# Graph message-passing layer followed by a mixture-of-experts feed-forward over 1250 nodes

A Trainium2 kernel in raw Bass, and a series of changes to it. Each change is traced through the code, then its result is given.

The kernel normalises ten chunks of 125 nodes, projects them into `node_tab`, and stores one record per edge in `edge_tab`. A loop over 46 halves of four 128-edge tiles then gathers records and node rows on gpsimd, builds filters on the tensor and scalar engines, forms messages on the vector engine, and sums them into `agg` through one-hot matmuls in PSUM. A second stage updates `x` chunk by chunk, normalises it again, computes gating logits, and runs 16 experts on gathered tokens. Buffers such as `region` and `shared` are carved anew for each stage. Each engine runs its own program, and only the semaphores order one engine's accesses against another's.

## The inputs

The reference program's inputs, by name, type and shape:

~~~text
x: float32 [1250, 512]
src: int32 [21250]
dst: int32 [21250]
edge_attr_20: float32 [21250, 20]
edge_attr_3: float32 [21250, 3]
edge_weight: float32 [21250]
L0_gnn_W_in2f_s: float32 [128, 128]
L0_gnn_W_in2f_v: float32 [128, 128]
L0_gnn_Wf1: float32 [20, 128]
L0_gnn_bf1: float32 [128]
L0_gnn_Wf2: float32 [128, 768]
L0_gnn_bf2: float32 [768]
L0_gnn_W1_s: float32 [256, 128]
L0_gnn_W1_v: float32 [256, 128]
L0_gnn_W2_s: float32 [128, 128]
L0_gnn_W2_v: float32 [128, 128]
L0_ffn_w_gating: float32 [512, 16]
L0_ffn_w1: float32 [16, 512, 256]
L0_ffn_w2: float32 [16, 256, 512]
~~~

## The kernel

This version passes the check below. Parts that the changes do not touch are left out, as marked.

~~~python
import concourse.bass as bass
from concourse import mybir
from contextlib import ExitStack
import numpy as np
F32 = mybir.dt.float32
BF16 = mybir.dt.bfloat16
I32 = mybir.dt.int32
U32 = mybir.dt.uint32
ALU = mybir.AluOpType
ACT = mybir.ActivationFunctionType
AX = mybir.AxisListType
N = 1250
E = 21250
D = 512
C = 128
NRBF = 20
P = 125
NC = N // P
EC = E // P
HALF = 4
PAIRS = (E + NC * 255) // 256
TILES = 2 * PAIRS
HALVES = TILES // HALF
PEEL = 6
LOOPS = (HALVES - PEEL) // 4
SLOTCOLS = (HALVES + 2) * HALF
REC = 26
R_W, R_U, R_DST, R_SRC = 20, 21, 24, 25
KS = 5
KS_ACT = 4
STEPS = EC // KS
NE = 16
CAP = min(N, N * 4 // NE)
SJ = 3
SP = CAP // SJ
RING = 4
HID = 256
LN2 = float(np.log(2.0))
EPS = 1e-5
# ... lines 40 to 42 left out
def wait_if(eng, sem, value):
    if isinstance(value, int) and value <= 0:
        return
    eng.wait_ge(sem, value)
def wait_apart(eng, sem, value, tick):
    if isinstance(value, int):
        wait_if(eng, sem, value)
    else:
        eng.wait_ge(sem, value)
        eng.sem_inc(tick)
def build(nc, x_in, src_in, dst_in, ea_in, ev_in, ew_in, win_s, win_v, wf1_in, bf1_in, wf2_in, bf2_in,
          w1s_in, w1v_in, w2s_in, w2v_in, wg_in, we1_in, we2_in, out):
    ctx = ExitStack()
    with ctx:
        def sb(name, shape, dt=F32):
            return ctx.enter_context(nc.sbuf_tensor(name, shape, dt))
        def sem(name):
            return ctx.enter_context(nc.semaphore(name))
        def carve(flat):
            used = [0]
            def piece(parts, shape, dt=F32):
                n = int(np.prod(shape))
                words = n if dt != BF16 else n // 2
                ap = flat[0:parts, used[0]:used[0] + words]
                used[0] += words
                assert used[0] <= flat.shape[1] and words * (1 if dt != BF16 else 2) == n
                if dt != F32:
                    ap = ap.bitcast(dt)
                names = "abcdef"[:len(shape)]
                if len(shape) > 1:
                    ap = ap.rearrange(f"p ({' '.join(names)}) -> p {' '.join(names)}",
                                      **dict(zip(names, shape)))
                return ap
            return piece
        node_tab = nc.dram_tensor("node_tab", [N, D], F32).ap()
        edge_tab = nc.dram_tensor("edge_tab", [E, REC], F32).ap()
        y_tab = nc.dram_tensor("y_tab", [N, D], F32).ap()
        expert_tab = nc.dram_tensor("expert_tab", [NE * CAP, D], F32).ap()
# ... lines 81 to 83 left out
        edge_w = sb("edge_w", [P, EC])
        part_i = sb("part_i", [128, 1], I32)
        part_f = sb("part_f", [128, 1])
        ident = sb("ident", [128, 128])
        tri = sb("tri", [P, P])
        ones = sb("ones", [P, P])
        ones3 = sb("ones3", [3, 128], BF16)
        win_s_sb = sb("win_s_sb", [C, C])
        win_v_sb = sb("win_v_sb", [C, C])
        wf1 = sb("wf1", [NRBF, C])
        bf1 = sb("bf1", [C, 1])
        wf2_raw = sb("wf2_raw", [C, 4 * C])
        wf2 = sb("wf2", [C, 4, C])
        bf2_raw = sb("bf2_raw", [3, 4 * C])
        bf2_rest = sb("bf2_rest", [3, 4 * C])
        bf2_parts = sb("bf2_parts", [3, 3, 4 * C], BF16)
        bf2_split = sb("bf2_split", [3, 4, C], BF16)
        w1_raw = sb("w1_raw", [C, 2, 2, C])
        w1 = sb("w1", [C, 2, 2, C])
        w2_raw = sb("w2_raw", [C, 2, C])
        w2 = sb("w2", [C, 2, C])
        wg = sb("wg", [C, 4, NE])
        we1 = sb("we1", [128, 2, 4, HID])
        we2 = sb("we2", [128, 2, 2, D])
        x = sb("x", [P, NC, D])
        stats = sb("stats", [P, NC, 6])
        ln_t = sb("ln_t", [P, 6, NC])
        rstd = sb("rstd", [P, NC])
        shift = sb("shift", [P, NC])
        xn = sb("xn", [P, 2, D])
        xT = sb("xT", [128, 2, 4 * P])
        tab_sb = sb("tab_sb", [P, 2, D])
        region = sb("region", [128, NC * 8 * C])
        agg = region[0:P, :].rearrange("p (c m) -> p c m", c=NC)
        o = 0
        ea = region[0:P, o:o + EC * NRBF].rearrange("p (k f) -> p k f", f=NRBF)
        o += EC * NRBF
        ge = region[0:P, o:o + (NC + 1) * EC].rearrange("p (b k) -> p b k", b=NC + 1)
        o += (NC + 1) * EC
        ind_flat = region[0:P, o:o + NC * EC]
        ind = ind_flat.rearrange("p (b k) -> p b k", b=NC)
        o += NC * EC
        incl_flat = region[0:P, o:o + NC * EC]
        incl = incl_flat.rearrange("p (b k) -> p b k", b=NC)
        assert o + NC * EC <= NC * 8 * C
        bin_reset = sb("bin_reset", [P, NC, EC])
        ev = sb("ev", [P, EC, 3])
        ew = sb("ew", [P, EC])
        src_i = sb("src_i", [P, EC], I32)
        dst_i = sb("dst_i", [P, EC], I32)
        srcf = sb("srcf", [P, EC])
        chunkf = sb("chunkf", [P, EC])
        lane_f = sb("lane_f", [P, EC])
        lane_neg = sb("lane_neg", [P, EC])
        tile_f = sb("tile_f", [P, EC])
        cnt = sb("cnt", [P, 8, NC])
        cnt_i = sb("cnt_i", [P, NC], I32)
        thr = sb("thr", [P, NC + 1])
        shared = sb("shared", [128, EC * (REC + 4 + 3) + KS * (128 + 2 * TILES) + 2 * KS_ACT * 128])
        early = carve(shared)
        rec_all = early(P, [EC, REC])
# ... lines 145 to 153 left out
        pair_f = sb("pair_f", [1, 2, PAIRS])
        pair_chunk = sb("pair_chunk", [1, PAIRS], I32)
        idx4 = sb("idx4", [128, 2, HALF], U32)
        rec = sb("rec", [128, 4, HALF, REC])
        rec_u = rec[:].bitcast(U32)
        rv = sb("rv", [128, 2, HALF])
        onehot = sb("onehot", [128, 8, P])
        loop = carve(shared)
        xg = loop(128, [8, 4, C])
        fT = sb("fT", [NRBF, HALF * 128])
        sp_t = sb("sp_t", [128, 3, 512])
        h = sb("h", [128, 2, 512])
        dot = sb("dot", [128, 3, C])
        msg = loop(128, [4, 9, C])
        chunks = carve(shared)
        aggc = chunks(P, [2, 8 * C])
        aT = chunks(C, [2, 8, P])
        sT = sb("sT", [C, 3, P])
        spT = sb("spT", [C, 2, P])
        vT = sb("vT", [C, 2, 3, P])
        late = carve(region)
        g = late(P, [10, NC, NE])
        gs = late(P, [16, NC])
# ... lines 177 to 195 left out
        ps = ctx.enter_context(nc.psum_tensor("ps", [128, 8, 512], F32))
# ... lines 197 to 213 left out
        s_xT = sem("s_xT")
        s_tabmm = sem("s_tabmm")
        s_tabsb = sem("s_tabsb")
        s_tabst = [sem(f"s_tabst{b}") for b in range(2)]
        s_wprep = sem("s_wprep")
        s_recf = sem("s_recf")
        s_recv = sem("s_recv")
        s_rect = sem("s_rect")
        s_reset = sem("s_reset")
        s_unit = sem("s_unit")
        s_rowtot = sem("s_rowtot")
        s_cntmm = sem("s_cntmm")
        s_slotoh = sem("s_slotoh")
        s_lane = sem("s_lane")
        s_labs = sem("s_labs")
        s_laneoh = sem("s_laneoh")
        s_invmm = sem("s_invmm")
        s_idx = sem("s_idx")
        s_agg0 = sem("s_agg0")
# ... lines 233 to 290 left out
        def halves(eng, step, last=None):
            for q in range(PEEL):
                step(q, q % 4, q // 4, q // 2)
            with eng.Fori(0, LOOPS) as i:
                for k in range(PEEL, PEEL + 4):
                    step(4 * i + k, k % 4, i + k // 4, 2 * i + k // 2)
        def twos(eng, count, step):
            for c in range(2):
                step(c, c, 0)
            with eng.Fori(1, count // 2) as i:
                for b in range(2):
                    step(2 * i + b, b, i)
        def ahead(eng, count, step):
            for c in range(2):
                step(c, c, 0, lambda k: True)
            with eng.Fori(1, count // 2 - 1) as i:
                for b in range(2):
                    step(2 * i + b, b, i, lambda k: True)
            for c in range(count - 2, count):
                step(c, c % 2, c // 2, lambda k, c=c: c + k < count)
        @block.sync
        def _(sp):
# ... lines 313 to 325 left out
            def store_tab(c, b, n):
                wait_apart(sp, s_tabsb, c + 1, s_sp_tick)
                sp.dma_start(node_tab[bass.ds(P * c, P), :], tab_sb[:, b, :]).then_inc(s_tabst[b], 16)
            twos(sp, NC, store_tab)
            sp.wait_ge(s_recf, 1)
            sp.wait_ge(s_recv, 1)
            sp.dma_start(edge_tab.rearrange("(p k) r -> p k r", k=EC), rec_all[:]).then_inc(s_rect, 16)
            def load_expert(e, b):
                sp.dma_start(we1[:, b, :, :].rearrange("p a h -> p (a h)").rearrange("p (a h) -> p a h", a=4),
                             we1_in[bass.ds(e, 1), :, :].rearrange("o (a p) h -> p (o a) h", p=128)).then_inc(s_we[b], 16)
                sp.dma_start(we2[:, b, :, :],
                             we2_in[bass.ds(e, 1), :, :].rearrange("o (a p) d -> p (o a) d", p=128)).then_inc(s_we[b], 16)
            load_expert(0, 0)
            load_expert(1, 1)
            def store_y(c, b, n):
                wait_apart(sp, s_yn, c + 1, s_sp_tick)
                sp.dma_start(y_tab[bass.ds(P * c, P), :], xn[:, b, :]).then_inc(s_yst[b], 16)
            twos(sp, NC, store_y)
            def expert(e, b, n):
                wait_apart(sp, s_yoa, 2 * e + 2, s_sp_tick)
                wait_apart(sp, s_yov, e + 1, s_sp_tick)
                sp.dma_start(expert_tab[bass.ds(CAP * e, CAP), :].rearrange("(j p) d -> p j d", p=SP),
                             yo[:, b, :, :]).then_inc(s_yost[b], 16)
            def expert_and_load(e, b, n):
                expert(e, b, n)
                load_expert(e + 2, b)
# ... lines 352 to 361 left out
            sp.wait_ge(s_outst, 16 * NC)
        @block.gpsimd
        def _(pool):
            nc.gpsimd.iota(iota_i[:], pattern=[[1, 256]], base=0, channel_multiplier=0).then_inc(s_pool_const, 1)
            nc.gpsimd.iota(edge_i[:], pattern=[[1, EC]], base=0, channel_multiplier=EC).then_inc(s_pool_const, 1)
            nc.gpsimd.iota(part_i[:], pattern=[[1, 1]], base=0, channel_multiplier=1).then_inc(s_pool_const, 1)
            nc.gpsimd.memset(ident[:], 0.0).then_inc(s_pool_const, 1)
            nc.gpsimd.memset(tri[:], 1.0).then_inc(s_pool_const, 1)
            nc.gpsimd.memset(ones[:], 1.0).then_inc(s_pool_const, 1)
            nc.gpsimd.memset(ones3[:], 1.0).then_inc(s_pool_const, 1)
            nc.gpsimd.memset(bin_reset[:], 1.0).then_inc(s_reset, 1)
            pool.wait_ge(s_reset, 1)
            nc.gpsimd.memset(bin_reset[:, :, 0:1], 0.0).then_inc(s_reset, 1)
            pool.wait_ge(s_pool_const, 7)
            nc.gpsimd.affine_select(out=ident[:], in_=ident[:], compare_op=ALU.not_equal, fill=1.0, base=0,
                                    pattern=[[-1, 128]], channel_multiplier=1).then_inc(s_pool_const, 1)
            nc.gpsimd.affine_select(out=tri[:], in_=tri[:], compare_op=ALU.is_gt, fill=0.0, base=0,
                                    pattern=[[1, P]], channel_multiplier=-1).then_inc(s_pool_const, 1)
            pc = [0]
            def link(ins):
                pc[0] += 1
                ins.then_inc(s_pool_step, 1)
                pool.wait_ge(s_pool_step, pc[0])
# ... lines 385 to 412 left out
            def gather_rec(q, m4, n4, n2):
                b = m4 % 2
                nc.gpsimd.tensor_copy(idx4[:, b, :], idx_all[:, bass.ds(HALF * q, HALF)]).then_inc(s_idx4, 1)
                wait_apart(pool, s_idx4, q + 1, s_pool_tick)
                wait_apart(pool, s_scat, HALF * (q - 3), s_pool_tick)
                for t in range(HALF):
                    nc.gpsimd.indirect_dma_start(
                        rec[:, m4, t, :], None, edge_tab,
                        bass.IndirectOffsetOnAxis(ap=idx4[:, b, t:t + 1], axis=0)).then_inc(s_recin[m4], 16)
            def gather_xg(q, m4, n4, n2):
                wait_apart(pool, s_recin[m4], 64 * (n4 + 1), s_pool_tick)
                for t in range(HALF):
                    slot = HALF * (m4 % 2) + t
                    wait_apart(pool, s_msgv, HALF * (q - 2) + t + 1, s_pool_tick)
                    nc.gpsimd.indirect_dma_start(
                        xg[:, slot, :, :].rearrange("p a c -> p (a c)"), None, node_tab,
                        bass.IndirectOffsetOnAxis(ap=rec_u[:, m4, t, R_DST:R_DST + 1], axis=0)
                    ).then_inc(s_xgin[m4 % 2], 16)
            def weights_of(q, m4, n4, n2):
                wait_apart(pool, s_onehot, HALF * (q - 1), s_pool_tick)
                nc.gpsimd.tensor_tensor(rv[:, m4 % 2, :], rec[:, m4, :, R_W],
                                        valid[:, bass.ds(HALF * q, HALF)], ALU.mult).then_inc(s_rv, 1)
            pool.wait_ge(s_idx, 1)
            pool.wait_ge(s_rect, 16)
# ... lines 437 to 442 left out
            def step(q, m4, n4, n2):
                gather_rec(q + 2, (m4 + 2) % 4, n4 + (m4 + 2) // 4, n2 + 1)
                gather_xg(q + 1, (m4 + 1) % 4, n4 + (m4 + 1) // 4, n2 + (m4 + 1) // 2 - m4 // 2)
                weights_of(q + 1, (m4 + 1) % 4, n4 + (m4 + 1) // 4, n2)
# ... lines 447 to 450 left out
            def copy_agg(j, b, n):
                if not isinstance(j, int) or j >= 2:
                    wait_apart(pool, s_aggT, j + 1, s_pool_tick)
                nc.gpsimd.tensor_copy(aggc[:, b, :], agg[:, bass.ds(j + 2, 1), :].rearrange("p o m -> p (o m)")).then_inc(s_aggc, 1)
            twos(pool, NC - 2, copy_agg)
            pool.wait_ge(s_eidx, 1)
            for b in range(2):
                pool.wait_ge(s_yst[b], 16 * (NC // 2))
            def gather_tokens(e, b, n):
                wait_apart(pool, s_xdT, 3 * (e - 1), s_pool_tick)
                nc.gpsimd.tensor_copy(eidx3[:, b, :], eidx[:, bass.ds(SJ * e, SJ)]).then_inc(s_e3, 1)
                wait_apart(pool, s_e3, e + 1, s_pool_tick)
                for j in range(SJ):
                    nc.gpsimd.indirect_dma_start(
                        xd[:, b, j, :], None, y_tab,
                        bass.IndirectOffsetOnAxis(ap=eidx3[:, b, j:j + 1], axis=0)).then_inc(s_xdin[b], 16)
            twos(pool, NE, gather_tokens)
            gather_tokens(NE, NE % 2, NE // 2)
# ... lines 469 to 472 left out
            for c in range(NC):
                wait_if(pool, s_out, c - RING + 1)
                for a in range(2):
                    nc.gpsimd.indirect_dma_start(
                        yg[:, c % RING, a, :], None, expert_tab,
                        bass.IndirectOffsetOnAxis(ap=cslot[:, a, c:c + 1], axis=0)).then_inc(s_ygin[c % RING], 16)
        @block.scalar
        def _(act):
            chain = [0]
            def link(ins):
                chain[0] += 1
                ins.then_inc(s_act, 1)
                act.wait_ge(s_act, chain[0])
            act.dma_start(ea, ea_in.rearrange("(p k) f -> p k f", k=EC)).then_inc(s_eain, 16)
            act.dma_start(win_s_sb[:], win_s).then_inc(s_winf, 16)
            act.dma_start(win_v_sb[:], win_v).then_inc(s_winf, 16)
            act.dma_start(wf1[:], wf1_in).then_inc(s_winf, 16)
            act.dma_start(bf1[:], bf1_in.rearrange("(c a) -> c a", a=1)).then_inc(s_winf, 16)
            act.wait_ge(s_eain, 16)
            nc.scalar.copy(rec_all[:, :, 0:NRBF], ea).then_inc(s_recf, 1)
            act.wait_ge(s_stats, 1)
            nc.scalar.activation(ln_t[:, 3, :], ln_t[:, 2, :], ACT.Sqrt).then_inc(s_sqrt, 1)
            act.wait_ge(s_nrm2, 1)
            nc.scalar.activation(nrm[:, 1, :], nrm[:, 0, :], ACT.Sqrt).then_inc(s_sqrt, 1)
            act.wait_ge(s_norm, 1)
            def norm_x(c, b):
                wait_if(act, s_xnT, c - 1)
                nc.scalar.activation(xn[:, b, :], x[:, bass.ds(c, 1), :].rearrange("p o d -> p (o d)"), ACT.Identity,
                                     bias=shift[:, bass.ds(c, 1)], scale=rstd[:, bass.ds(c, 1)]).then_inc(s_xn, 1)
            def copy_xT(c, b):
                act.wait_ge(s_xnT, c + 1)
                wait_if(act, s_tabmm, c - 1)
                nc.scalar.copy(xT[:, b, :], ps[:, 6 + b, 0:4 * P]).then_inc(s_xT, 1)
            def copy_tab(c, b, n):
                act.wait_ge(s_tabmm, c + 1)
                wait_if(act, s_tabst[b], 16 * n)
                nc.scalar.copy(tab_sb[:, b, :], ps[0:P, 4 + b, :]).then_inc(s_tabsb, 1)
            norm_x(0, 0)
            norm_x(1, 1)
            copy_xT(0, 0)
            def project(c, b, n, more):
                if more(1):
                    copy_xT(c + 1, 1 - b)
                if more(2):
                    norm_x(c + 2, b)
                copy_tab(c, b, n)
            ahead(act, NC, project)
            act.wait_ge(s_lane, 1)
            def lane_distance(j, b):
                wait_if(act, s_laneoh, j - 1)
                for k in range(KS_ACT):
                    ins = nc.scalar.activation(lane_abs[:, b, k, :], iota_f[0:P, 0:128], ACT.Abs,
                                               bias=lane_neg[:, bass.ds(KS * (NC + j) + k, 1)])
                ins.then_inc(s_labs, 1)
            def lane_step(j, b, n, more):
                if more(1):
                    lane_distance(j + 1, 1 - b)
                act.wait_ge(s_labs, j + 1)
                act.wait_ge(s_invmm, NC + j - 1)
                nc.scalar.activation(lane_oh[:, b, 0:KS_ACT, :], lane_abs[:, b, :, :], ACT.Relu, bias=1.0,
                                     scale=-1.0).then_inc(s_laneoh, 1)
            lane_distance(0, 0)
            ahead(act, STEPS - NC, lane_step)
            def copy_features(q):
                act.wait_ge(s_recT, q + 1)
                wait_if(act, s_hmm, q)
                nc.scalar.copy(fT[:], ps[0:NRBF, 6, :]).then_inc(s_fT, 1)
            def softplus_exp(q):
                act.wait_ge(s_hmm, q + 1)
                wait_if(act, s_h, q)
                nc.scalar.activation(sp_t[:, 0, :], ps[:, 7, :], ACT.Abs, bias=bf1[:, 0:1]).then_inc(s_act, 1)
                nc.scalar.activation(sp_t[:, 2, :], ps[:, 7, :], ACT.Relu, bias=bf1[:, 0:1]).then_inc(s_hread, 1)
                act.wait_ge(s_act, 2 * q + 1)
                nc.scalar.activation(sp_t[:, 1, :], sp_t[:, 0, :], ACT.Exp, scale=-1.0).then_inc(s_act, 1)
            def softplus_ln(q):
                act.wait_ge(s_act, 2 * q + 2)
                nc.scalar.activation(sp_t[:, 0, :], sp_t[:, 1, :], ACT.Ln, bias=1.0).then_inc(s_sp, 1)
            def scaled(q, m4, t):
                act.wait_ge(s_sc, HALF * q + t + 1)
                for i in range(3):
                    ins = nc.scalar.activation(msg[:, t, 5 + i, :], msg[:, t, 8, :], ACT.Copy,
                                               scale=rec[:, m4, t, R_U + i:R_U + i + 1])
                ins.then_inc(s_msga, 1)
            act.wait_ge(s_winf, 64)
            act.preload_act_table_set("natural_log_exp_and_others")
            copy_features(0)
            softplus_exp(0)
            softplus_ln(0)
            copy_features(1)
            def step(q, m4, n4, n2):
                scaled(q, m4, 0)
                scaled(q, m4, 1)
                softplus_exp(q + 1)
                softplus_ln(q + 1)
                scaled(q, m4, 2)
                copy_features(q + 2)
                scaled(q, m4, 3)
            halves(act, step)
            chain[0] = 2 * (HALVES + 1)
            def copy_aT(c, b):
                act.wait_ge(s_aggT, c + 1)
                wait_if(act, s_sv, c - 1)
                nc.scalar.copy(aT[:, b, 4:8, :], ps[:, 2 * b + 1, 0:4 * P].rearrange("p (m n) -> p m n", m=4)).then_inc(s_aTa, 1)
            def chunk(c, b, n, more):
                act.wait_ge(s_sv, c + 1)
                wait_if(act, s_spT, c)
                nc.scalar.activation(sT[:, 0, :], ps[:, 6 + b, 0:P], ACT.Abs).then_inc(s_act, 1)
# ... lines 580 to 582 left out
                act.wait_ge(s_act, chain[0] + 2 * c + 2)
                nc.scalar.activation(sT[:, 0, :], sT[:, 1, :], ACT.Ln, bias=1.0).then_inc(s_spa, 1)
                if more(2):
                    copy_aT(c + 2, b)
            copy_aT(0, 0)
            copy_aT(1, 1)
            ahead(act, NC, chunk)
            chain[0] += 2 * NC
            act.wait_ge(s_stats, 2)
            nc.scalar.activation(ln_t[:, 3, :], ln_t[:, 2, :], ACT.Sqrt).then_inc(s_sqrt, 1)
            act.preload_act_table_set("natural_log_exp_and_others")
            act.wait_ge(s_norm, 2)
            def norm_y(c, b, n):
                wait_if(act, s_ynT, c - 1)
                wait_if(act, s_yst[b], 16 * n)
                nc.scalar.activation(xn[:, b, :], x[:, bass.ds(c, 1), :].rearrange("p o d -> p (o d)"), ACT.Identity,
                                     bias=shift[:, bass.ds(c, 1)], scale=rstd[:, bass.ds(c, 1)]).then_inc(s_yn, 1)
            def norm(c, b, n, more):
                act.wait_ge(s_ynT, c + 1)
                wait_if(act, s_lgmm, c - 1)
                nc.scalar.copy(xT[:, b, :], ps[:, b, 0:4 * P]).then_inc(s_yT, 1)
                if more(2):
                    norm_y(c + 2, b, n + 1)
            norm_y(0, 0, 0)
            norm_y(1, 1, 0)
            ahead(act, NC, norm)
            act.wait_ge(s_gmax, 1)
            nc.scalar.activation(g[:, 1, :, :], g[:, 0, :, :], ACT.Exp).then_inc(s_gexp, 1)
            def expert(e, b, n):
                for a in range(2):
                    act.wait_ge(s_hid, 2 * e + a + 1)
                    if a == 0:
                        wait_if(act, s_eo, 3 * e)
                    nc.scalar.activation(hT[:, a, :], ps[:, 3 + a, 0:CAP], ACT.Relu).then_inc(s_hT, 1)
                wait_if(act, s_yost[b], 16 * n)
                for j in range(2):
                    act.wait_ge(s_eo, 3 * e + j + 1)
                    nc.scalar.copy(yo[:, b, j, :], ps[0:SP, 5 + j, :]).then_inc(s_yoa, 1)
            twos(act, NE, expert)
        @block.vector
        def _(dve):
            chain = [0]
            def link(ins):
                chain[0] += 1
                ins.then_inc(s_dve, 1)
                dve.wait_ge(s_dve, chain[0])
# ... lines 629 to 641 left out
            def norm_scales(which):
                me, mo = stats[:, :, 1], stats[:, :, 4]
                link(v.tensor_tensor(ln_t[:, 0, :], me, mo, ALU.add))
                link(v.tensor_tensor(ln_t[:, 1, :], me, mo, ALU.subtract))
                link(v.tensor_tensor(ln_t[:, 2, :], stats[:, :, 2], stats[:, :, 5], ALU.add))
                link(v.tensor_scalar(ln_t[:, 4, :], ln_t[:, 1, :], 0.5, None, ALU.mult))
                link(v.tensor_tensor(ln_t[:, 5, :], ln_t[:, 4, :], ln_t[:, 4, :], ALU.mult))
                link(v.tensor_scalar(ln_t[:, 4, :], ln_t[:, 2, :], 1.0 / D, EPS, ALU.mult, ALU.add))
                v.tensor_tensor(ln_t[:, 2, :], ln_t[:, 4, :], ln_t[:, 5, :], ALU.add).then_inc(s_stats, 1)
            def norm_finish(which):
                link(v.reciprocal(ln_t[:, 4, :], ln_t[:, 3, :]))
                link(v.tensor_tensor(ln_t[:, 5, :], ln_t[:, 2, :], ln_t[:, 4, :], ALU.mult))
                link(v.tensor_tensor(ln_t[:, 4, :], ln_t[:, 5, :], ln_t[:, 3, :], ALU.add))
                link(v.tensor_scalar(ln_t[:, 5, :], ln_t[:, 4, :], 0.5, None, ALU.mult))
                link(v.reciprocal(rstd[:], ln_t[:, 5, :]))
                v.scalar_tensor_tensor(shift[:], ln_t[:, 0, :], -0.5, rstd[:], ALU.mult, ALU.mult).then_inc(s_norm, 1)
# ... lines 658 to 677 left out
            with dve.Fori(0, NC) as c:
                v.bn_stats(stats[:, bass.ds(c, 1), :].rearrange("p o s -> p (o s)"),
                           x[:, bass.ds(c, 1), :].rearrange("p o d -> p (o d)")).then_inc(s_dve, 1)
            chain[0] += NC
            dve.wait_ge(s_dve, chain[0])
# ... lines 683 to 695 left out
            def tile_step(s, b, n, lanes_from=KS_ACT):
                wait_if(dve, s_invmm, s - 1)
                for k in range(KS):
                    col = KS * s + k
                    if k >= lanes_from:
                        v.tensor_scalar(lane_oh[:, b, k, :], iota_f[0:P, 0:128], lane_f[:, bass.ds(col, 1)], None,
                                        ALU.is_equal)
                    ins = v.tensor_scalar(tile_oh[:, b, k, :], iota_f[0:P, 0:TILES], tile_f[:, bass.ds(col, 1)],
                                          edge_w[:, bass.ds(col, 1)], ALU.is_equal, ALU.mult)
                ins.then_inc(s_slotoh, 1)
# ... lines 706 to 729 left out
            def make_h(q, b):
                dve.wait_ge(s_sp, q + 1)
                wait_if(dve, s_w, HALF * (q - 1))
                v.scalar_tensor_tensor(h[:, b, :], sp_t[:, 2, :], -LN2, sp_t[:, 0, :], ALU.add, ALU.add).then_inc(s_h, 1)
            def messages(q, m4, n2, t):
                T = HALF * q + t
# ... lines 736 to 738 left out
                W = ps[:, t % 2, :].rearrange("p (g c) -> p g c", g=4)
# ... lines 740 to 755 left out
                dve.wait_ge(s_dot3, T + 1)
                v.tensor_tensor(m[:, 4, :], W[:, 2, :], dot[:, 2, :], ALU.mult).then_inc(s_msgv, 1)
            def accumulate(j, b):
                chunk = dve.value_load(pair_chunk[0:1, bass.ds(j, 1)], min_val=0, max_val=NC - 1)
                dve.wait_ge(s_scat, 2 * j + 2)
                wait_if(dve, s_acc, j)
                to = agg[:, bass.ds(chunk, 1), :].rearrange("p o m -> p (o m)")
                v.tensor_tensor(to, to, ps[0:P, 2 + 2 * b:4 + 2 * b, :].rearrange("p a m -> p (a m)"),
                                ALU.add).then_inc(s_acc, 1)
            def one_hot(q, m4, t):
                slot = HALF * (m4 % 2) + t
                if t == 0:
                    dve.wait_ge(s_rv, q + 1)
                wait_if(dve, s_scat, HALF * (q - 2) + t + 1)
                v.tensor_scalar(onehot[:, slot, :], iota_f[:, 0:P], rec[:, m4, t, R_SRC:R_SRC + 1],
                                rv[:, m4 % 2, t:t + 1], ALU.is_equal, ALU.mult).then_inc(s_onehot, 1)
# ... lines 772 to 774 left out
            def step(q, m4, n4, n2):
                after = (m4 + 1) % 4
                messages(q, m4, n2, 0)
                one_hot(q + 1, after, 0)
                messages(q, m4, n2, 1)
                one_hot(q + 1, after, 1)
                if not (isinstance(q, int) and q == 0):
                    accumulate(2 * q - 1, 1)
                messages(q, m4, n2, 2)
                one_hot(q + 1, after, 2)
                make_h(q + 1, after % 2)
                messages(q, m4, n2, 3)
                one_hot(q + 1, after, 3)
                accumulate(2 * q, 0)
            halves(dve, step)
            accumulate(PAIRS - 1, 1)
            def copy_aT(c, b):
                dve.wait_ge(s_aggT, c + 1)
                wait_if(dve, s_sv, c - 1)
                v.tensor_copy(aT[:, b, 0:4, :], ps[:, 2 * b, 0:4 * P].rearrange("p (m n) -> p m n", m=4)).then_inc(s_aTv, 1)
            def chunk(c, b, n, more):
                dve.wait_ge(s_sv, c + 1)
                wait_if(dve, s_o, c - 1)
# ... lines 798 to 807 left out
                dve.wait_ge(s_x1, c + 1)
                v.bn_stats(stats[:, bass.ds(c, 1), :].rearrange("p o s -> p (o s)"), xc).then_inc(s_dve, 1)
            copy_aT(0, 0)
            copy_aT(1, 1)
# ... lines 812 to 816 left out
            norm_finish(1)
            def logits(c, b, n):
                dve.wait_ge(s_lgmm, c + 1)
                v.tensor_copy(g[:, 2, bass.ds(c, 1), :].rearrange("p o e -> p (o e)"), ps[0:P, 2 + b, 0:NE]).then_inc(s_lg, 1)
            twos(dve, NC, logits)
            dve.wait_ge(s_lg, NC)
            def by_expert(a):
                return a.unsqueeze(2).broadcast_to([P, NC, NE])
# ... lines 825 to 891 left out
            def copy_xd(e, b, n):
                wait_if(dve, s_hid, 2 * e)
                for j in range(SJ):
                    dve.wait_ge(s_xdT, SJ * e + j + 1)
                    v.tensor_copy(xdT[:, :, SP * j:SP * j + SP],
                                  ps[:, j, 0:4 * SP].rearrange("p (a n) -> p a n", a=4)).then_inc(s_xdTsb, 1)
            def expert(e, b, n):
                copy_xd(e + 1, 1 - b, n)
                wait_if(dve, s_yost[b], 16 * n)
                dve.wait_ge(s_eo, 3 * e + 3)
                v.tensor_copy(yo[:, b, 2, :], ps[0:SP, 7, :]).then_inc(s_yov, 1)
            copy_xd(0, 0, 0)
            twos(dve, NE, expert)
            for c in range(NC):
# ... lines 906 to 908 left out
                v.scalar_tensor_tensor(x[:, c, :], yg[:, c % RING, 1, :], gs[:, 3, c:c + 1], x[:, c, :],
                                       ALU.mult, ALU.add).then_inc(s_out, 1)
        @block.tensor
        def _(pe):
            mm = nc.tensor.matmul
            pe.wait_ge(s_pool_const, 9)
            pe.wait_ge(s_rowtot, 1)
            mm(ps[0:P, 0, 0:NC], tri[:], cnt[:, 0, :], start=True, stop=True)
            mm(ps[0:P, 0, 16:16 + NC], ones[:], cnt[:, 0, :], start=True, stop=True).then_inc(s_cntmm, 1)
            pe.wait_ge(s_winf, 64)
            def transposes_of_xn(b, bank, signal):
                for m in range(4):
                    part = xn[:, b, 0:C] if m == 0 else xn[:, b, C + m - 1:D:3]
                    ins = nc.tensor.transpose(ps[:, bank, P * m:P * m + P], part, ident[0:P, 0:P])
                ins.then_inc(signal, 1)
            def xn_T(c, b):
                pe.wait_ge(s_xn, c + 1)
                wait_if(pe, s_xT, c - 1)
                transposes_of_xn(b, 6 + b, s_xnT)
            def invert(s, b, lanes_of_act=True):
                pe.wait_ge(s_slotoh, s + 1)
                if lanes_of_act:
                    pe.wait_ge(s_laneoh, s - NC + 1)
                for k in range(KS):
                    first, last = isinstance(s, int) and s == k == 0, isinstance(s, int) and s == STEPS - 1 and k == KS - 1
                    ins = mm(ps[:, 1, 0:2 * TILES], lane_oh[:, b, k, :], tile_oh[:, b, k, :].bitcast(BF16),
                             start=first, stop=last)
                ins.then_inc(s_invmm, 1)
            def project(c, b, n, more):
                if more(1):
                    xn_T(c + 1, 1 - b)
                pe.wait_ge(s_xT, c + 1)
                wait_if(pe, s_tabsb, c - 1)
                for m in range(4):
                    ins = mm(ps[0:P, 4 + b, C * m:C * m + C], xT[:, b, P * m:P * m + P],
                             (win_s_sb if m == 0 else win_v_sb)[:], start=True, stop=True)
                ins.then_inc(s_tabmm, 1)
                invert(c, b, False)
            xn_T(0, 0)
            ahead(pe, NC, project)
            with pe.Fori(NC // 2, STEPS // 2 - 1) as i:
                for b in range(2):
                    invert(2 * i + b, b)
            invert(STEPS - 2, 0)
            invert(STEPS - 1, 1)
            def records(q, m4, n4):
                pe.wait_ge(s_recin[m4], 64 * (n4 + 1))
                wait_if(pe, s_fT, q)
                for t in range(HALF):
                    ins = nc.tensor.transpose(ps[0:NRBF, 6, 128 * t:128 * t + 128], rec[:, m4, t, 0:NRBF], ident[:])
                ins.then_inc(s_recT, 1)
            def hidden(q):
                pe.wait_ge(s_fT, q + 1)
                wait_if(pe, s_hread, q)
                mm(ps[:, 7, :], wf1[:], fT[:], start=True, stop=True).then_inc(s_hmm, 1)
            def filters(q, b, t):
                if t == 0:
                    pe.wait_ge(s_h, q + 1)
                wait_if(pe, s_msgv, HALF * q + t - 1)
                mm(ps[:, t % 2, :], h[:, b, 128 * t:128 * t + 128], wf2[:].rearrange("p g c -> p (g c)"),
                   start=True, stop=False)
                mm(ps[:, t % 2, :], ones3[:], bf2_split[:].rearrange("p g c -> p (g c)"),
                   start=False, stop=True).then_inc(s_w, 1)
            def sum_edges(q, m4, t):
                T = HALF * q + t
                pe.wait_ge(s_onehot, T + 1)
                pe.wait_ge(s_msgv, T + 1)
                pe.wait_ge(s_msga, T + 1)
                pair = t // 2
                if t % 2 == 0:
                    wait_if(pe, s_acc, 2 * q + pair - 1)
                for half in range(2):
                    ins = mm(ps[0:P, 2 + 2 * pair + half, :], onehot[:, HALF * (m4 % 2) + t, :],
                             msg[:, t, 4 * half:4 * half + 4, :].rearrange("p m c -> p (m c)"),
                             start=t % 2 == 0, stop=t % 2 == 1)
                ins.then_inc(s_scat, 1)
            pe.wait_ge(s_tabsb, NC)
            pe.wait_ge(s_wprep, 1)
            records(0, 0, 0)
            hidden(0)
            records(1, 1, 0)
            filters(0, 0, 0)
            filters(0, 0, 1)
            def step(q, m4, n4, n2):
                b = m4 % 2
                hidden(q + 1)
                filters(q, b, 2)
                sum_edges(q, m4, 0)
                filters(q, b, 3)
                sum_edges(q, m4, 1)
                filters(q + 1, 1 - b, 0)
                sum_edges(q, m4, 2)
                records(q + 2, (m4 + 2) % 4, n4 + (m4 + 2) // 4)
                filters(q + 1, 1 - b, 1)
                sum_edges(q, m4, 3)
            halves(pe, step)
            pe.wait_ge(s_acc, PAIRS)
            def sums_T(c, b, sums):
                wait_if(pe, s_aggc, c - 1)
                wait_if(pe, s_aTv, c - 1)
                wait_if(pe, s_aTa, c - 1)
                for m in range(8):
                    ins = nc.tensor.transpose(ps[:, 2 * b + m // 4, P * (m % 4):P * (m % 4) + P],
                                              sums[:, C * m:C * (m + 1)], ident[0:P, 0:P])
                ins.then_inc(s_aggT, 1)
            def products(c, b):
# ... lines 1015 to 1022 left out
                mm(ps[:, 4 + b, P:4 * P], w1[:, 1, 1, :], aT[:, b, 1:4, :].rearrange("p m n -> p (m n)"),
                   start=False, stop=True).then_inc(s_sv, 1)
            def outputs(c, b):
                pe.wait_ge(s_spT, c + 1)
                pe.wait_ge(s_vT, c + 1)
                mm(ps[0:P, 6 + b, 0:C], spT[:, b, :], w2[:, 0, :], start=True, stop=True)
                for i in range(3):
                    ins = mm(ps[0:P, 6 + b, C * (i + 1):C * (i + 2)], vT[:, b, i, :], w2[:, 1, :], start=True, stop=True)
                ins.then_inc(s_o, 1)
            def chunk(c, b, n, more):
                if more(2):
                    sums_T(c + 2, b, aggc[:, b, :])
                if more(1):
                    products(c + 1, 1 - b)
                outputs(c, b)
            sums_T(0, 0, agg[:, 0, :])
            sums_T(1, 1, agg[:, 1, :])
            products(0, 0)
            ahead(pe, NC, chunk)
            def yn_T(c, b):
                pe.wait_ge(s_yn, c + 1)
                wait_if(pe, s_yT, c - 1)
                for m in range(4):
                    ins = nc.tensor.transpose(ps[:, b, P * m:P * m + P], xn[:, b, C * m:C * m + C], ident[0:P, 0:P])
                ins.then_inc(s_ynT, 1)
            def logits(c, b, n, more):
                if more(1):
                    yn_T(c + 1, 1 - b)
                pe.wait_ge(s_yT, c + 1)
                wait_if(pe, s_lg, c - 1)
                for m in range(4):
                    ins = mm(ps[0:P, 2 + b, 0:NE], xT[:, b, P * m:P * m + P], wg[:, m, :], start=m == 0, stop=m == 3)
                ins.then_inc(s_lgmm, 1)
            yn_T(0, 0)
            ahead(pe, NC, logits)
            pe.wait_ge(s_masks, 1)
            masks = g[:, 4:6, :, :].rearrange("p a c e -> p (a c e)")
            mm(ps[0:P, 4, 0:320], tri[:], masks, start=True, stop=True)
            mm(ps[0:P, 5, 0:320], ones[:], masks, start=True, stop=True).then_inc(s_cum, 1)
            pe.wait_ge(s_eoh, 1)
            for a in range(2):
                for c in range(NC):
                    ins = mm(ps[0:SP, 6, 0:6 * NE], elane_oh[:, a, c, :],
                             etile_oh[:, a, c, :, :].rearrange("p w t -> p (w t)"),
                             start=a == 0 and c == 0, stop=a == 1 and c == NC - 1)
            ins.then_inc(s_einv, 1)
            def tokens_T(e, b, n):
                pe.wait_ge(s_xdin[b], 48 * (n + 1))
                for j in range(SJ):
                    wait_if(pe, s_xdTsb, SJ * (e - 1) + j + 1)
                    for m in range(4):
                        ins = nc.tensor.transpose(ps[:, j, SP * m:SP * m + SP], xd[:, b, j, C * m:C * m + C],
                                                  ident[0:SP, 0:SP])
                    ins.then_inc(s_xdT, 1)
            pe.wait_ge(s_eidx, 1)
            tokens_T(0, 0, 0)
            def expert(e, b, n):
                pe.wait_ge(s_we[b], 32 * (n + 1))
                pe.wait_ge(s_xdTsb, SJ * e + SJ)
                for a in range(2):
                    wait_if(pe, s_hT, 2 * (e - 1) + a + 1)
                    for m in range(4):
                        ins = mm(ps[:, 3 + a, 0:CAP], we1[:, b, m, 128 * a:128 * a + 128], xdT[:, m, :],
                                 start=m == 0, stop=m == 3)
                    ins.then_inc(s_hid, 1)
                tokens_T(e + 1, 1 - b, n + b)
                pe.wait_ge(s_hT, 2 * e + 2)
                for j in range(SJ):
                    if j < 2:
                        wait_if(pe, s_yoa, 2 * (e - 1) + j + 1)
                    else:
                        wait_if(pe, s_yov, e)
                    for a in range(2):
                        ins = mm(ps[0:SP, 5 + j, :], hT[:, a, SP * j:SP * j + SP], we2[:, b, a, :],
                                 start=a == 0, stop=a == 1)
                    ins.then_inc(s_eo, 1)
            twos(pe, NE, expert)
_INS = ["x", "src", "dst", "edge_attr_20", "edge_attr_3", "edge_weight", "L0_gnn_W_in2f_s", "L0_gnn_W_in2f_v",
        "L0_gnn_Wf1", "L0_gnn_bf1", "L0_gnn_Wf2", "L0_gnn_bf2", "L0_gnn_W1_s", "L0_gnn_W1_v", "L0_gnn_W2_s",
        "L0_gnn_W2_v", "L0_ffn_w_gating", "L0_ffn_w1", "L0_ffn_w2"]
def kernel(**inputs):
# ... lines 1104 to 1109 left out
    for name in _INS:
        a = _np.ascontiguousarray(inputs[name])
        arrays[f"in_{name}_dram"] = a
        args.append(nc.dram_tensor(f"in_{name}_dram", a.shape, _mybir.dt.from_np(a.dtype), kind="ExternalInput").ap())
    out = nc.dram_tensor("out_dram", (N, D), F32, kind="ExternalOutput").ap()
# ... lines 1115 to 1118 left out
~~~

## The check

Each version is built for the chip and then run in the instruction-level simulator with its race detector on. The run must end, and the outputs must be finite and agree with the reference within bounds. A version can fail by a data race (a PSUM bank conflict among them), a semaphore race, a deadlock, NaN or inf, wrong values, a read of memory that it has not written, or a refusal by the build. The simulator fills memory that was never written with NaN and refuses most reads of bytes that still belong to an earlier tile.

## Change 1, to the kernel above

~~~diff
--- before.py
+++ after.py
@@ -24,7 +24,8 @@
 PEEL = 6
 LOOPS = (HALVES - PEEL) // 4
 SLOTCOLS = (HALVES + 2) * HALF
-REC = 26
+REC = 32
+USED = 26
 R_W, R_U, R_DST, R_SRC = 20, 21, 24, 25
 KS = 5
 KS_ACT = 4
@@ -90,7 +91,7 @@
         ones3 = sb("ones3", [3, 128], BF16)
         win_s_sb = sb("win_s_sb", [C, C])
         win_v_sb = sb("win_v_sb", [C, C])
-        wf1 = sb("wf1", [NRBF, C])
+        wf1 = sb("wf1", [128, HALF, C])
         bf1 = sb("bf1", [C, 1])
         wf2_raw = sb("wf2_raw", [C, 4 * C])
         wf2 = sb("wf2", [C, 4, C])
@@ -160,7 +161,7 @@
         onehot = sb("onehot", [128, 8, P])
         loop = carve(shared)
         xg = loop(128, [8, 4, C])
-        fT = sb("fT", [NRBF, HALF * 128])
+        fT = sb("fT", [128, 128])
         sp_t = sb("sp_t", [128, 3, 512])
         h = sb("h", [128, 2, 512])
         dot = sb("dot", [128, 3, C])
@@ -220,6 +221,8 @@
         s_recv = sem("s_recv")
         s_rect = sem("s_rect")
         s_reset = sem("s_reset")
+        s_zeros = sem("s_zeros")
+        s_wf1in = sem("s_wf1in")
         s_unit = sem("s_unit")
         s_rowtot = sem("s_rowtot")
         s_cntmm = sem("s_cntmm")
@@ -369,6 +372,8 @@
             nc.gpsimd.memset(tri[:], 1.0).then_inc(s_pool_const, 1)
             nc.gpsimd.memset(ones[:], 1.0).then_inc(s_pool_const, 1)
             nc.gpsimd.memset(ones3[:], 1.0).then_inc(s_pool_const, 1)
+            nc.gpsimd.memset(wf1[:], 0.0).then_inc(s_zeros, 1)
+            nc.gpsimd.memset(rec_all[:, :, USED:REC], 0.0)
             nc.gpsimd.memset(bin_reset[:], 1.0).then_inc(s_reset, 1)
             pool.wait_ge(s_reset, 1)
             nc.gpsimd.memset(bin_reset[:, :, 0:1], 0.0).then_inc(s_reset, 1)
@@ -486,8 +491,10 @@
             act.dma_start(ea, ea_in.rearrange("(p k) f -> p k f", k=EC)).then_inc(s_eain, 16)
             act.dma_start(win_s_sb[:], win_s).then_inc(s_winf, 16)
             act.dma_start(win_v_sb[:], win_v).then_inc(s_winf, 16)
-            act.dma_start(wf1[:], wf1_in).then_inc(s_winf, 16)
             act.dma_start(bf1[:], bf1_in.rearrange("(c a) -> c a", a=1)).then_inc(s_winf, 16)
+            act.wait_ge(s_zeros, 1)
+            for t in range(HALF):
+                act.dma_start(wf1[REC * t:REC * t + NRBF, t, :], wf1_in).then_inc(s_wf1in, 16)
             act.wait_ge(s_eain, 16)
             nc.scalar.copy(rec_all[:, :, 0:NRBF], ea).then_inc(s_recf, 1)
             act.wait_ge(s_stats, 1)
@@ -536,7 +543,7 @@
             def copy_features(q):
                 act.wait_ge(s_recT, q + 1)
                 wait_if(act, s_hmm, q)
-                nc.scalar.copy(fT[:], ps[0:NRBF, 6, :]).then_inc(s_fT, 1)
+                nc.scalar.copy(fT[:], ps[:, 6, 0:128]).then_inc(s_fT, 1)
             def softplus_exp(q):
                 act.wait_ge(s_hmm, q + 1)
                 wait_if(act, s_h, q)
@@ -553,7 +560,7 @@
                     ins = nc.scalar.activation(msg[:, t, 5 + i, :], msg[:, t, 8, :], ACT.Copy,
                                                scale=rec[:, m4, t, R_U + i:R_U + i + 1])
                 ins.then_inc(s_msga, 1)
-            act.wait_ge(s_winf, 64)
+            act.wait_ge(s_winf, 48)
             act.preload_act_table_set("natural_log_exp_and_others")
             copy_features(0)
             softplus_exp(0)
@@ -915,7 +922,7 @@
             pe.wait_ge(s_rowtot, 1)
             mm(ps[0:P, 0, 0:NC], tri[:], cnt[:, 0, :], start=True, stop=True)
             mm(ps[0:P, 0, 16:16 + NC], ones[:], cnt[:, 0, :], start=True, stop=True).then_inc(s_cntmm, 1)
-            pe.wait_ge(s_winf, 64)
+            pe.wait_ge(s_winf, 48)
             def transposes_of_xn(b, bank, signal):
                 for m in range(4):
                     part = xn[:, b, 0:C] if m == 0 else xn[:, b, C + m - 1:D:3]
@@ -954,13 +961,14 @@
             def records(q, m4, n4):
                 pe.wait_ge(s_recin[m4], 64 * (n4 + 1))
                 wait_if(pe, s_fT, q)
-                for t in range(HALF):
-                    ins = nc.tensor.transpose(ps[0:NRBF, 6, 128 * t:128 * t + 128], rec[:, m4, t, 0:NRBF], ident[:])
-                ins.then_inc(s_recT, 1)
+                nc.tensor.transpose(ps[:, 6, 0:128], rec[:, m4, :, :].rearrange("p t r -> p (t r)"),
+                                    ident[:]).then_inc(s_recT, 1)
             def hidden(q):
                 pe.wait_ge(s_fT, q + 1)
                 wait_if(pe, s_hread, q)
-                mm(ps[:, 7, :], wf1[:], fT[:], start=True, stop=True).then_inc(s_hmm, 1)
+                for t in range(HALF):
+                    ins = mm(ps[:, 7, 128 * t:128 * t + 128], wf1[:, t, :], fT[:], start=True, stop=True)
+                ins.then_inc(s_hmm, 1)
             def filters(q, b, t):
                 if t == 0:
                     pe.wait_ge(s_h, q + 1)
@@ -984,6 +992,7 @@
                 ins.then_inc(s_scat, 1)
             pe.wait_ge(s_tabsb, NC)
             pe.wait_ge(s_wprep, 1)
+            pe.wait_ge(s_wf1in, 64)
             records(0, 0, 0)
             hidden(0)
             records(1, 1, 0)
~~~

The change pads each record to 32 words, transposes a half's four records at once, and multiplies `fT` by four zero-padded copies of the weights in `wf1`. Two things are to be checked: whether every word of `rec` that meets a zero row of `wf1` is finite, and whether the memset of `rec_all[:, :, USED:REC]`, which increments no semaphore, is complete before sync stores `rec_all` to `edge_tab`.

`records` and `copy_features` put all 128 words of a half's four records into `fT`, and `wf1[:, t, :]` holds weights in 20 rows and zeros in 108. Words 0 to 19 of a record come from `ea`. `R_W` and `R_U`, words 20 to 23, already multiply into the kernel's finite outputs. `R_SRC` must equal an entry of `iota_f` in `one_hot`, and `R_DST`, a row number below 1250 read through `rec_u`, is zero or a subnormal float. Words 26 to 31 are the memset's zeros. All are finite.

That memset stands on gpsimd before `memset(bin_reset[:], 1.0)`, over the same 125 partitions. The Trainium skill's GPSIMD Engine Reference says that each core starts an instruction after finishing its share of the previous one. So `pool.wait_ge(s_reset, 1)` covers both, and the `affine_select` bringing `s_pool_const` to 9 follows. The tensor engine waits for 9 before `project` raises `s_tabmm`; `copy_tab` then raises `s_tabsb`, which `store_tab` awaits on sync ahead of the `rec_all` store.

Three loads give `s_winf` 48; four, after `s_zeros`, give `s_wf1in` 64.

Verdict: it passes the check.

Result: the version passed the check.

## Change 2, to the kernel above

~~~diff
--- before.py
+++ after.py
@@ -915,7 +915,7 @@
             pe.wait_ge(s_rowtot, 1)
             mm(ps[0:P, 0, 0:NC], tri[:], cnt[:, 0, :], start=True, stop=True)
             mm(ps[0:P, 0, 16:16 + NC], ones[:], cnt[:, 0, :], start=True, stop=True).then_inc(s_cntmm, 1)
-            pe.wait_ge(s_winf, 64)
+            pe.wait_ge(s_winf, 48)
             def transposes_of_xn(b, bank, signal):
                 for m in range(4):
                     part = xn[:, b, 0:C] if m == 0 else xn[:, b, C + m - 1:D:3]
~~~

The change lowers the tensor engine's wait on `s_winf`, which four loads of the scalar queue raise by 16 each, from 64 to 48. Two things are to be checked: whether `s_winf` at 48 means that `win_s_sb` and `win_v_sb` have landed in full before `project` reads them, and whether `wf1` has landed, by some other wait, before `hidden` reads it.

The scalar queue issues four loads on `s_winf`: `win_s_sb`, `win_v_sb`, `wf1` and `bf1`, 64 in all. The Trainium skill's page "DMA: Bandwidth & Descriptors" states that completion is not FIFO per issuing engine and that an intermediate value does not tell which bytes have landed. A value of 48 can therefore come from the first three loads, or from `win_v_sb`, `wf1` and `bf1` with `win_s_sb` still in flight. No other printed wait holds the tensor engine for these weights: `s_xT` and `s_tabsb` follow scalar copies of activations, and the scalar engine's own wait on `s_winf` stands much later, ahead of `copy_features(0)`.

`hidden` reads `wf1` after `pe.wait_ge(s_fT, q + 1)`. `copy_features` raises `s_fT`, and the scalar engine reaches it only past `act.wait_ge(s_winf, 64)`, which needs all four loads in full. That place holds.

The break is the wait `pe.wait_ge(s_winf, 48)`. It can pass on different sets of loads, and the `m == 0` matmul of `project` may then read a `win_s_sb` that has not landed.

Verdict: it fails with a semaphore race.

Result: the version failed with a semaphore race.

~~~text
SemaphoreRace: PE (I-3915) waits for semaphore $108 s_winf >= 48, which can be met by Activation (I-1018) (incremented it to 16), Activation (I-1019) (incremented it to 32), Activation (I-1020) (incremented it to 48) and also by Activation (I-1019) (incremented it to 32), Activation (I-1020) (incremented it to 48), Activation (I-1021) (incremented it to 64): on hardware the wait may pass after either.
~~~

## Change 3, on top of change 1

This one passes the check and is taken as given; later changes start from it.

~~~diff
--- before.py
+++ after.py
@@ -24,8 +24,7 @@
 PEEL = 6
 LOOPS = (HALVES - PEEL) // 4
 SLOTCOLS = (HALVES + 2) * HALF
-REC = 32
-USED = 26
+REC, USED = 128 // HALF, 26
 R_W, R_U, R_DST, R_SRC = 20, 21, 24, 25
 KS = 5
 KS_ACT = 4
@@ -128,6 +127,7 @@
         incl = incl_flat.rearrange("p (b k) -> p b k", b=NC)
         assert o + NC * EC <= NC * 8 * C
         bin_reset = sb("bin_reset", [P, NC, EC])
+        yn = region[0:P, NC * (8 * C - D):].rearrange("p (c d) -> p c d", c=NC)
         ev = sb("ev", [P, EC, 3])
         ew = sb("ew", [P, EC])
         src_i = sb("src_i", [P, EC], I32)
@@ -342,7 +342,8 @@
             load_expert(1, 1)
             def store_y(c, b, n):
                 wait_apart(sp, s_yn, c + 1, s_sp_tick)
-                sp.dma_start(y_tab[bass.ds(P * c, P), :], xn[:, b, :]).then_inc(s_yst[b], 16)
+                sp.dma_start(y_tab[bass.ds(P * c, P), :],
+                             yn[:, bass.ds(c, 1), :].rearrange("p o d -> p (o d)")).then_inc(s_yst[b], 16)
             twos(sp, NC, store_y)
             def expert(e, b, n):
                 wait_apart(sp, s_yoa, 2 * e + 2, s_sp_tick)
@@ -599,19 +600,18 @@
             nc.scalar.activation(ln_t[:, 3, :], ln_t[:, 2, :], ACT.Sqrt).then_inc(s_sqrt, 1)
             act.preload_act_table_set("natural_log_exp_and_others")
             act.wait_ge(s_norm, 2)
-            def norm_y(c, b, n):
-                wait_if(act, s_ynT, c - 1)
-                wait_if(act, s_yst[b], 16 * n)
-                nc.scalar.activation(xn[:, b, :], x[:, bass.ds(c, 1), :].rearrange("p o d -> p (o d)"), ACT.Identity,
+            def norm_y(c):
+                nc.scalar.activation(yn[:, bass.ds(c, 1), :].rearrange("p o d -> p (o d)"),
+                                     x[:, bass.ds(c, 1), :].rearrange("p o d -> p (o d)"), ACT.Identity,
                                      bias=shift[:, bass.ds(c, 1)], scale=rstd[:, bass.ds(c, 1)]).then_inc(s_yn, 1)
             def norm(c, b, n, more):
                 act.wait_ge(s_ynT, c + 1)
                 wait_if(act, s_lgmm, c - 1)
                 nc.scalar.copy(xT[:, b, :], ps[:, b, 0:4 * P]).then_inc(s_yT, 1)
                 if more(2):
-                    norm_y(c + 2, b, n + 1)
-            norm_y(0, 0, 0)
-            norm_y(1, 1, 0)
+                    norm_y(c + 2)
+            norm_y(0)
+            norm_y(1)
             ahead(act, NC, norm)
             act.wait_ge(s_gmax, 1)
             nc.scalar.activation(g[:, 1, :, :], g[:, 0, :, :], ACT.Exp).then_inc(s_gexp, 1)
@@ -1052,18 +1052,18 @@
                 pe.wait_ge(s_yn, c + 1)
                 wait_if(pe, s_yT, c - 1)
                 for m in range(4):
-                    ins = nc.tensor.transpose(ps[:, b, P * m:P * m + P], xn[:, b, C * m:C * m + C], ident[0:P, 0:P])
+                    ins = nc.tensor.transpose(ps[:, b, P * m:P * m + P], yn[:, c, C * m:C * m + C], ident[0:P, 0:P])
                 ins.then_inc(s_ynT, 1)
-            def logits(c, b, n, more):
-                if more(1):
+            yn_T(0, 0)
+            for c in range(NC):
+                b = c % 2
+                if c + 1 < NC:
                     yn_T(c + 1, 1 - b)
                 pe.wait_ge(s_yT, c + 1)
                 wait_if(pe, s_lg, c - 1)
                 for m in range(4):
                     ins = mm(ps[0:P, 2 + b, 0:NE], xT[:, b, P * m:P * m + P], wg[:, m, :], start=m == 0, stop=m == 3)
                 ins.then_inc(s_lgmm, 1)
-            yn_T(0, 0)
-            ahead(pe, NC, logits)
             pe.wait_ge(s_masks, 1)
             masks = g[:, 4:6, :, :].rearrange("p a c e -> p (a c e)")
             mm(ps[0:P, 4, 0:320], tri[:], masks, start=True, stop=True)
~~~

## Change 4, on top of change 3

~~~diff
--- before.py
+++ after.py
@@ -127,7 +127,7 @@
         incl = incl_flat.rearrange("p (b k) -> p b k", b=NC)
         assert o + NC * EC <= NC * 8 * C
         bin_reset = sb("bin_reset", [P, NC, EC])
-        yn = region[0:P, NC * (8 * C - D):].rearrange("p (c d) -> p c d", c=NC)
+        yn = region[0:P, 0:NC * D].rearrange("p (c d) -> p c d", c=NC)
         ev = sb("ev", [P, EC, 3])
         ew = sb("ew", [P, EC])
         src_i = sb("src_i", [P, EC], I32)
~~~

The change moves `yn` from the upper half of `region` to its first `NC * D` columns. Two things are to be checked: whether the last reads of the `agg` chunks in those columns have ended before `norm_y` writes there, and whether `store_y` and `yn_T` have finished reading each `yn` chunk before the vector engine writes `g` or another `late` piece in the same columns.

The first 5120 columns of `region` hold `agg` chunks 0 to 4. The tensor engine transposes chunks 0 and 1 from `agg` itself. `copy_agg` moves chunks 2 to 9 to `aggc`, and `sums_T` for chunk 9 waits for `s_aggc` at 8. The scalar engine's `copy_aT` for chunk 9 waits for `s_aggT` at 10 before `norm_y(0)`, so those reads have ended.

`g` is the first `late` piece, columns 0 to 1599, and `g[:, 2, 0, :]` is columns 320 to 335, inside `yn` chunk 0. That chunk has two readers. `yn_T(0, 0)` precedes the matmuls that raise `s_lgmm` to 1, for which `logits` waits. `store_y` for chunk 0 waits for `s_yn` at 1 and raises `s_yst[0]` when it completes. The path through `s_ynT`, `s_yT` and `s_lgmm` never waits for `s_yst[0]`, and the vector engine's earlier work stands before `norm_finish(1)`, on which `norm_y` depends.

The first copy in `logits` can thus overwrite columns that the store is still reading, and `y_tab` may then receive gating logits as node values.

Verdict: it fails with a data race.

Result: the version failed with a data race.

~~~text
RaceCondition: Single-core race (core 0)
WRITE(region) without proper synchronization with prior op READ(region) that updates s_yst0 to 16, but this WRITE only waited on s_yst0 >= 0. The prior op is SDMA packets on HWDGE queue of SP (qSPDynamicHW) engines 0,1,2,3,4 (#29 on engine 0).
Prior Instruction I-109 :  SP DMACopy wait:S[s_yn]>=1 out=[dt.float32@y_tab_set:[[512, 125], [1, 512]]] in=[dt.float32@region_set:[[10240, 125], [1, 512]]] queue=qSPDynamicHW mode=Copy oob_is_err=True cce_op=AluOpType.bypass single_packet=False ant_dge_precooked=True  update:S[s_yst0]+=16
Current Instruction I-3631 : DVE TensorCopy wait:S[s_lgmm]>=1 out=[dt.float32@region_set+320:[[10240, 125], [1, 16]]] in=[dt.float32@ps_set+1024:[[4096, 125], [1, 16]]]  update:S[s_lg]++1
~~~
